# Renaming the per-tile position flags in the feed-forward branch's local attention, beside the token-shift column of the transposed block

A Trainium2 kernel in Tile, reviewed for correctness before it was run.

## The reference

~~~python
import numpy as np
import jax
import jax.numpy as jnp
def _softmax(x, axis=-1):
    return jax.nn.softmax(x, axis=axis)
def _gelu(x):
    return jax.nn.gelu(x, approximate=True)
def _silu(x):
    return jax.nn.silu(x)
def _sigmoid(x):
    return jax.nn.sigmoid(x)
def _layernorm(x, axis=-1, eps=1e-05):
    m = jnp.mean(x, axis=axis, keepdims=True)
    v = jnp.var(x, axis=axis, keepdims=True)
    return (x - m) / jnp.sqrt(v + eps)
def _scatter_add(tgt, idx, src, axis=0):
    return tgt.at[idx].add(src)
def _segment_sum(src, seg, n):
    return jax.ops.segment_sum(src, seg, n)
kernel_name = 'mk_prb_d1_jaxref_r4_3da668'
def setup_inputs(seed: int=0):
    np.random.seed(seed)
    _w = jnp.asarray
    def _L0_attn_setup():
        import jax, jax.numpy as jnp
        import numpy as np
        DIM = 256
        HEADS = 16
        DIM_HEAD = 64
        WINDOW = 64
        NEG = -1000000000.0
        def rms_norm(x, gamma, size):
            nrm = jnp.sqrt(jnp.sum(x * x, axis=-1, keepdims=True))
            return x / jnp.maximum(nrm, 1e-12) * size ** 0.5 * gamma
        def sliding_window_attention(q, k, v, window):
            b, h, S, d = q.shape
            Bk = window
            nb = S // Bk
            qb = q.reshape(b, h, nb, Bk, d)
            kb = k.reshape(b, h, nb, Bk, d)
            vb = v.reshape(b, h, nb, Bk, d)
            k_prev = jnp.pad(kb, ((0, 0), (0, 0), (1, 0), (0, 0), (0, 0)))[:, :, :nb]
            v_prev = jnp.pad(vb, ((0, 0), (0, 0), (1, 0), (0, 0), (0, 0)))[:, :, :nb]
            kctx = jnp.concatenate([k_prev, kb], axis=3)
            vctx = jnp.concatenate([v_prev, vb], axis=3)
            scale = 1.0 / jnp.sqrt(jnp.asarray(d, q.dtype))
            scores = jnp.einsum('bhnqd,bhnkd->bhnqk', qb, kctx) * scale
            qi = jnp.arange(Bk)[:, None]
            kj = jnp.arange(2 * Bk)[None, :]
            diff = Bk + qi - kj
            base = (diff >= 0) & (diff <= window)
            blk = jnp.arange(nb)[:, None, None]
            key_exists = (blk - 1) * Bk + kj[None] >= 0
            mask = base[None] & key_exists
            scores = jnp.where(mask[None, None], scores, NEG)
            attn = jax.nn.softmax(scores, axis=-1)
            out = jnp.einsum('bhnqk,bhnkd->bhnqd', attn, vctx)
            return out.reshape(b, h, S, d)
        key = jax.random.key(seed)
        ks = jax.random.split(key, 6)
        b, S = (2, 1024)
        dim_inner = HEADS * DIM_HEAD
        x = jax.random.normal(ks[0], (b, S, DIM), dtype=jnp.float32)
        gamma = jnp.ones((DIM,), dtype=jnp.float32)
        W_qkv = jax.random.normal(ks[1], (DIM, 3 * dim_inner), dtype=jnp.float32) * 0.02
        W_gates = jax.random.normal(ks[2], (DIM, HEADS), dtype=jnp.float32) * 0.02
        b_gates = jnp.zeros((HEADS,), dtype=jnp.float32)
        W_out = jax.random.normal(ks[3], (dim_inner, DIM), dtype=jnp.float32) * 0.02
        return {'x': x, 'gamma': gamma, 'W_qkv': W_qkv, 'W_gates': W_gates, 'b_gates': b_gates, 'W_out': W_out}
    _L0_attn_in = _L0_attn_setup()
    def _L0_ffn_setup():
        import jax, jax.numpy as jnp
        import numpy as np
        DIM = 256
        DEPTH = 2
        HEADS = 8
        DIM_HEAD = 64
        WINDOW = 128
        INNER = HEADS * DIM_HEAD
        HID = int(DIM * 4 * 2 / 3)
        B, N = (2, 2048)
        QK_SCALE = 8.0
        def shift_token(t):
            t1, t2 = jnp.split(t, 2, axis=-1)
            t2 = jnp.pad(t2, ((0, 0), (1, 0), (0, 0)))[:, :-1]
            return jnp.concatenate([t1, t2], axis=-1)
        def l2norm(t):
            return t / jnp.clip(jnp.linalg.norm(t, axis=-1, keepdims=True), 1e-12)
        def rotate_half(x):
            x1, x2 = jnp.split(x, 2, axis=-1)
            return jnp.concatenate([-x2, x1], axis=-1)
        def rotary_xpos(q, k):
            n = q.shape[-2]
            half_idx = jnp.arange(0, DIM_HEAD, 2, dtype=jnp.float32)
            inv_freq = 1.0 / 10000.0 ** (half_idx / DIM_HEAD)
            t = jnp.arange(n, dtype=jnp.float32)
            freqs = t[:, None] * inv_freq[None, :]
            freqs = jnp.concatenate([freqs, freqs], axis=-1)
            base = (half_idx + 0.4 * DIM_HEAD) / (1.4 * DIM_HEAD)
            power = (t - n // 2) / float(WINDOW // 2)
            scale = base[None, :] ** power[:, None]
            scale = jnp.concatenate([scale, scale], axis=-1)
            cos, sin = (jnp.cos(freqs), jnp.sin(freqs))
            q = q * cos * scale + rotate_half(q) * sin * scale
            k = k * cos / scale + rotate_half(k) * sin / scale
            return (q, k)
        def local_attention(q, k, v):
            b, h, n, d = q.shape
            w = n // WINDOW
            bq = q.reshape(b, h, w, WINDOW, d) * QK_SCALE
            bk = k.reshape(b, h, w, WINDOW, d)
            bv = v.reshape(b, h, w, WINDOW, d)
            def look_around(t):
                p = jnp.pad(t, ((0, 0), (0, 0), (1, 0), (0, 0), (0, 0)))
                return jnp.concatenate([p[:, :, :w], p[:, :, 1:]], axis=3)
            bk, bv = (look_around(bk), look_around(bv))
            bt = jnp.arange(n).reshape(w, WINDOW)
            btp = jnp.pad(bt, ((1, 0), (0, 0)), constant_values=-1)
            btk = jnp.concatenate([btp[:w], btp[1:]], axis=1)
            sim = jnp.einsum('bhwid,bhwjd->bhwij', bq, bk)
            i = bt[:, :, None]
            j = btk[:, None, :]
            mask = (i < j) | (i > j + WINDOW) | (j == -1)
            sim = jnp.where(mask, -jnp.finfo(sim.dtype).max, sim)
            attn = jax.nn.softmax(sim, axis=-1)
            out = jnp.einsum('bhwij,bhwjd->bhwid', attn, bv)
            return out.reshape(b, h, n, d)
        def _layer(x, wqkv, qs, ksc, wo, lg, lb, w1, b1, w2, b2):
            b, n, _ = x.shape
            h = shift_token(x)
            qkv = h @ wqkv
            q, k, v = jnp.split(qkv, 3, axis=-1)
            to_heads = lambda t: t.reshape(b, n, HEADS, DIM_HEAD).transpose(0, 2, 1, 3)
            q, k, v = (to_heads(q), to_heads(k), to_heads(v))
            q = l2norm(q) * qs
            k = l2norm(k) * ksc
            q, k = rotary_xpos(q, k)
            o = local_attention(q, k, v)
            o = o.transpose(0, 2, 1, 3).reshape(b, n, INNER)
            x = x + o @ wo
            h = shift_token(x)
            mu = h.mean(-1, keepdims=True)
            var = h.var(-1, keepdims=True)
            h = (h - mu) / jnp.sqrt(var + 1e-05) * lg + lb
            h = h @ w1 + b1
            a, g = jnp.split(h, 2, axis=-1)
            h = a * jax.nn.gelu(g, approximate=False)
            x = x + h @ w2 + b2
            return x
        key = jax.random.key(seed)
        ks = jax.random.split(key, 6)
        return {'x': jax.random.normal(ks[0], (B, N, DIM), jnp.float32), 'wqkv': jax.random.normal(ks[1], (DEPTH, DIM, 3 * INNER), jnp.float32) * 0.02, 'q_scale': jnp.ones((DEPTH, DIM_HEAD), jnp.float32), 'k_scale': jnp.ones((DEPTH, DIM_HEAD), jnp.float32), 'wo': jax.random.normal(ks[2], (DEPTH, INNER, DIM), jnp.float32) * 0.02, 'ln_g': jnp.ones((DEPTH, DIM), jnp.float32), 'ln_b': jnp.zeros((DEPTH, DIM), jnp.float32), 'w1': jax.random.normal(ks[3], (DEPTH, DIM, 2 * HID), jnp.float32) * 0.02, 'b1': jnp.zeros((DEPTH, 2 * HID), jnp.float32), 'w2': jax.random.normal(ks[4], (DEPTH, HID, DIM), jnp.float32) * 0.02, 'b2': jnp.zeros((DEPTH, DIM), jnp.float32)}
    _L0_ffn_in = _L0_ffn_setup()
    _d = {'L0_attn_x': _L0_attn_in['x'], 'L0_attn_gamma': _L0_attn_in['gamma'], 'L0_attn_W_qkv': _L0_attn_in['W_qkv'], 'L0_attn_W_gates': _L0_attn_in['W_gates'], 'L0_attn_b_gates': _L0_attn_in['b_gates'], 'L0_attn_W_out': _L0_attn_in['W_out'], 'L0_ffn_wqkv': _L0_ffn_in['wqkv'], 'L0_ffn_q_scale': _L0_ffn_in['q_scale'], 'L0_ffn_k_scale': _L0_ffn_in['k_scale'], 'L0_ffn_wo': _L0_ffn_in['wo'], 'L0_ffn_ln_g': _L0_ffn_in['ln_g'], 'L0_ffn_ln_b': _L0_ffn_in['ln_b'], 'L0_ffn_w1': _L0_ffn_in['w1'], 'L0_ffn_b1': _L0_ffn_in['b1'], 'L0_ffn_w2': _L0_ffn_in['w2'], 'L0_ffn_b2': _L0_ffn_in['b2']}
    _x0 = _d['L0_attn_x']
    _d['L0_attn_x'] = jax.random.normal(jax.random.fold_in(jax.random.key(seed), 1), (4, 1024, 256), dtype=_x0.dtype)
    del _x0
    return _d
def reference(L0_attn_x, L0_attn_gamma, L0_attn_W_qkv, L0_attn_W_gates, L0_attn_b_gates, L0_attn_W_out, L0_ffn_wqkv, L0_ffn_q_scale, L0_ffn_k_scale, L0_ffn_wo, L0_ffn_ln_g, L0_ffn_ln_b, L0_ffn_w1, L0_ffn_b1, L0_ffn_w2, L0_ffn_b2):
    def _L0_attn_ref(x, gamma, W_qkv, W_gates, b_gates, W_out):
        import jax, jax.numpy as jnp
        import numpy as np
        DIM = 256
        HEADS = 16
        DIM_HEAD = 64
        WINDOW = 64
        NEG = -1000000000.0
        def rms_norm(x, gamma, size):
            nrm = jnp.sqrt(jnp.sum(x * x, axis=-1, keepdims=True))
            return x / jnp.maximum(nrm, 1e-12) * size ** 0.5 * gamma
        def sliding_window_attention(q, k, v, window):
            b, h, S, d = q.shape
            Bk = window
            nb = S // Bk
            qb = q.reshape(b, h, nb, Bk, d)
            kb = k.reshape(b, h, nb, Bk, d)
            vb = v.reshape(b, h, nb, Bk, d)
            k_prev = jnp.pad(kb, ((0, 0), (0, 0), (1, 0), (0, 0), (0, 0)))[:, :, :nb]
            v_prev = jnp.pad(vb, ((0, 0), (0, 0), (1, 0), (0, 0), (0, 0)))[:, :, :nb]
            kctx = jnp.concatenate([k_prev, kb], axis=3)
            vctx = jnp.concatenate([v_prev, vb], axis=3)
            scale = 1.0 / jnp.sqrt(jnp.asarray(d, q.dtype))
            scores = jnp.einsum('bhnqd,bhnkd->bhnqk', qb, kctx) * scale
            qi = jnp.arange(Bk)[:, None]
            kj = jnp.arange(2 * Bk)[None, :]
            diff = Bk + qi - kj
            base = (diff >= 0) & (diff <= window)
            blk = jnp.arange(nb)[:, None, None]
            key_exists = (blk - 1) * Bk + kj[None] >= 0
            mask = base[None] & key_exists
            scores = jnp.where(mask[None, None], scores, NEG)
            attn = jax.nn.softmax(scores, axis=-1)
            out = jnp.einsum('bhnqk,bhnkd->bhnqd', attn, vctx)
            return out.reshape(b, h, S, d)
        b, S, dim = x.shape
        xn = rms_norm(x, gamma, dim)
        qkv = xn @ W_qkv
        qkv = qkv.reshape(b, S, 3, HEADS, DIM_HEAD)
        q, k, v = [jnp.transpose(t, (0, 2, 1, 3)) for t in (qkv[:, :, 0], qkv[:, :, 1], qkv[:, :, 2])]
        out = sliding_window_attention(q, k, v, WINDOW)
        gates = xn @ W_gates + b_gates
        out = out * jax.nn.sigmoid(jnp.transpose(gates, (0, 2, 1)))[..., None]
        out = jnp.transpose(out, (0, 2, 1, 3)).reshape(b, S, HEADS * DIM_HEAD)
        return out @ W_out
    def _L0_ffn_ref(x, wqkv, q_scale, k_scale, wo, ln_g, ln_b, w1, b1, w2, b2):
        import jax, jax.numpy as jnp
        import numpy as np
        DIM = 256
        DEPTH = 2
        HEADS = 8
        DIM_HEAD = 64
        WINDOW = 128
        INNER = HEADS * DIM_HEAD
        HID = int(DIM * 4 * 2 / 3)
        B, N = (2, 2048)
        QK_SCALE = 8.0
        def shift_token(t):
            t1, t2 = jnp.split(t, 2, axis=-1)
            t2 = jnp.pad(t2, ((0, 0), (1, 0), (0, 0)))[:, :-1]
            return jnp.concatenate([t1, t2], axis=-1)
        def l2norm(t):
            return t / jnp.clip(jnp.linalg.norm(t, axis=-1, keepdims=True), 1e-12)
        def rotate_half(x):
            x1, x2 = jnp.split(x, 2, axis=-1)
            return jnp.concatenate([-x2, x1], axis=-1)
        def rotary_xpos(q, k):
            n = q.shape[-2]
            half_idx = jnp.arange(0, DIM_HEAD, 2, dtype=jnp.float32)
            inv_freq = 1.0 / 10000.0 ** (half_idx / DIM_HEAD)
            t = jnp.arange(n, dtype=jnp.float32)
            freqs = t[:, None] * inv_freq[None, :]
            freqs = jnp.concatenate([freqs, freqs], axis=-1)
            base = (half_idx + 0.4 * DIM_HEAD) / (1.4 * DIM_HEAD)
            power = (t - n // 2) / float(WINDOW // 2)
            scale = base[None, :] ** power[:, None]
            scale = jnp.concatenate([scale, scale], axis=-1)
            cos, sin = (jnp.cos(freqs), jnp.sin(freqs))
            q = q * cos * scale + rotate_half(q) * sin * scale
            k = k * cos / scale + rotate_half(k) * sin / scale
            return (q, k)
        def local_attention(q, k, v):
            b, h, n, d = q.shape
            w = n // WINDOW
            bq = q.reshape(b, h, w, WINDOW, d) * QK_SCALE
            bk = k.reshape(b, h, w, WINDOW, d)
            bv = v.reshape(b, h, w, WINDOW, d)
            def look_around(t):
                p = jnp.pad(t, ((0, 0), (0, 0), (1, 0), (0, 0), (0, 0)))
                return jnp.concatenate([p[:, :, :w], p[:, :, 1:]], axis=3)
            bk, bv = (look_around(bk), look_around(bv))
            bt = jnp.arange(n).reshape(w, WINDOW)
            btp = jnp.pad(bt, ((1, 0), (0, 0)), constant_values=-1)
            btk = jnp.concatenate([btp[:w], btp[1:]], axis=1)
            sim = jnp.einsum('bhwid,bhwjd->bhwij', bq, bk)
            i = bt[:, :, None]
            j = btk[:, None, :]
            mask = (i < j) | (i > j + WINDOW) | (j == -1)
            sim = jnp.where(mask, -jnp.finfo(sim.dtype).max, sim)
            attn = jax.nn.softmax(sim, axis=-1)
            out = jnp.einsum('bhwij,bhwjd->bhwid', attn, bv)
            return out.reshape(b, h, n, d)
        def _layer(x, wqkv, qs, ksc, wo, lg, lb, w1, b1, w2, b2):
            b, n, _ = x.shape
            h = shift_token(x)
            qkv = h @ wqkv
            q, k, v = jnp.split(qkv, 3, axis=-1)
            to_heads = lambda t: t.reshape(b, n, HEADS, DIM_HEAD).transpose(0, 2, 1, 3)
            q, k, v = (to_heads(q), to_heads(k), to_heads(v))
            q = l2norm(q) * qs
            k = l2norm(k) * ksc
            q, k = rotary_xpos(q, k)
            o = local_attention(q, k, v)
            o = o.transpose(0, 2, 1, 3).reshape(b, n, INNER)
            x = x + o @ wo
            h = shift_token(x)
            mu = h.mean(-1, keepdims=True)
            var = h.var(-1, keepdims=True)
            h = (h - mu) / jnp.sqrt(var + 1e-05) * lg + lb
            h = h @ w1 + b1
            a, g = jnp.split(h, 2, axis=-1)
            h = a * jax.nn.gelu(g, approximate=False)
            x = x + h @ w2 + b2
            return x
        for l in range(DEPTH):
            x = _layer(x, wqkv[l], q_scale[l], k_scale[l], wo[l], ln_g[l], ln_b[l], w1[l], b1[l], w2[l], b2[l])
        return x
    x = L0_attn_x
    xn = _layernorm(x, axis=-1)
    x = x + _L0_attn_ref(xn, L0_attn_gamma, L0_attn_W_qkv, L0_attn_W_gates, L0_attn_b_gates, L0_attn_W_out) + _L0_ffn_ref(xn, L0_ffn_wqkv, L0_ffn_q_scale, L0_ffn_k_scale, L0_ffn_wo, L0_ffn_ln_g, L0_ffn_ln_b, L0_ffn_w1, L0_ffn_b1, L0_ffn_w2, L0_ffn_b2)
    return x
_drawn_inputs = setup_inputs
def setup_inputs(seed=0):
    import zlib
    import numpy as np
    out = dict(_drawn_inputs(seed))
    spreads = {'L0_attn_gamma': (1.0, 0.6),
     'L0_attn_b_gates': (0.0, 0.8),
     'L0_ffn_q_scale': (1.0, 0.6),
     'L0_ffn_k_scale': (1.0, 0.6),
     'L0_ffn_ln_g': (1.0, 0.6),
     'L0_ffn_ln_b': (0.0, 2.0),
     'L0_ffn_b1': (0.0, 0.8),
     'L0_ffn_b2': (0.0, 0.365)}
    factors = {'L0_attn_W_qkv': 7.576,
     'L0_attn_W_gates': 8.0,
     'L0_attn_W_out': 7.579,
     'L0_ffn_wqkv': 3.387,
     'L0_ffn_wo': 3.315}
    for name, (base, spread) in spreads.items():
        noise = np.random.default_rng([zlib.crc32(name.encode()), seed]).standard_normal(out[name].shape)
        drawn = base * np.exp(spread * noise) if base else spread * noise
        out[name] = jnp.asarray(drawn.astype(out[name].dtype))
    for name, factor in factors.items():
        out[name] = (out[name] * factor).astype(out[name].dtype)
    return out
~~~

## The kernel before

This version read memory that it had not written, or went out of bounds:

~~~text
RuntimeError: Attempt to read data for sbuf tensor w85_153 (id: 84) accessed memory that's partially uninitialized
~~~

Parts that the change does not touch are left out, as marked.

~~~python
from contextlib import ExitStack
import concourse.bass as bass
import concourse.tile as tile
from concourse import mybir
from concourse._compat import with_exitstack
F32 = mybir.dt.float32
AF = mybir.ActivationFunctionType
ALU = mybir.AluOpType
AX = mybir.AxisListType
PSUM = bass.MemoryType.PSUM
P = 128
BATCH = 4
SEQ = 1024
DIM = 256
NC = DIM // P
TB = 256
NT = TB // P
NBLK = SEQ // TB
D = 64
HA = 16
PA = HA // 2
INA = HA * D
WA = 64
GA = 4
DEPTH = 2
HB = 8
PB = HB // 2
INB = HB * D
WB = 3 * D
HID = 682
NM = -(-HID // P)
TAIL = HID - (NM - 1) * P
EPS = 1e-5
BIG = 3.0e38
UNIT = NC * (TB + 1) + 2
N_UNIT = 92
N_GE = 4
N_SMALL = 40
LAG = 2
# ... lines 40 to 45 left out
class Op:
    __slots__ = (
        "us", "fn", "bufs", "fresh", "mode", "rank", "lat", "left", "ready", "users", "done",
        "start", "end", "eng", "name", "n",
    )
class Plan:
    LAT = {"PE": 0.25, "DVE": 0.3, "ACT": 0.3, "POOL": 0.3, "SP": 2.0}
    SLACK = {"DVE": 1.2, "POOL": 1.2}
    SWITCH = {"PE": 0.1, "ACT": 1.4}
    TURN = {"PE": 10.0, "ACT": 40.0}
    IDLE = 300.0
    LOOK = 200.0
# ... lines 58 to 62 left out
    def buf(self, kind):
        return Buf(kind)
    def op(self, us, fn, r=(), w=(), a=(), mode=None, lat=None, name=""):
        o = Op()
        o.us, o.fn, o.mode, o.lat, o.name = us, fn, mode, lat, name
        o.rank, o.n = self.rank, len(self.ops)
        if "PE" in us:
            self.rank += us["PE"]
        o.users, o.done, o.ready = [], False, 0.0
        deps = set()
# ... lines 73 to 90 left out
    def run(self):
# ... lines 92 to 95 left out
        def enter(o):
            for e in o.us:
                waiting[e].append(o)
        for o in self.ops:
            if not o.left:
                enter(o)
        oldest, out = 0, []
# ... lines 103 to 116 left out
        while len(out) < len(self.ops):
# ... lines 118 to 121 left out
            for e in engines:
                picks = []
                for o in waiting[e]:
# ... lines 125 to 129 left out
                    t = max(t, at[e])
                    turn = o.mode is not None and mode[e] is not None and o.mode != mode[e]
                    if turn and e in self.SWITCH:
                        t += self.SWITCH[e]
                    score = o.rank + self.IDLE * (t - at[e]) + (self.TURN[e] if turn else 0.0)
# ... lines 135 to 144 left out
            t, _, e, o = best
            for other in o.us:
                waiting[other].remove(o)
            o.done, o.start, o.end, o.eng = True, t, t + o.us[e] * self.SLACK.get(e, 1.0), e
            at[e] = o.end
            mode[e] = o.mode or mode[e]
            for b in o.bufs:
# ... lines 152 to 158 left out
                b.end = max(b.end, o.end)
                if not b.left and b.slot is not None:
                    self.free[b.kind].append([b.end + 0.1, b.slot[1]])
            give = o.end + (self.LAT[e] if o.lat is None else o.lat)
            for u in o.users:
                u.ready = max(u.ready, give)
                u.left -= 1
                if not u.left:
                    enter(u)
            out.append(o)
# ... lines 169 to 198 left out
):
# ... lines 200 to 202 left out
    const = ctx.enter_context(tc.tile_pool(name="const", bufs=1))
    work = ctx.enter_context(tc.tile_pool(name="work", bufs=1))
    psum = ctx.enter_context(tc.tile_pool(name="psum", bufs=1, space=PSUM))
    dram = ctx.enter_context(tc.tile_pool(name="dram", bufs=1, space=bass.MemoryType.DRAM))
    plan = Plan(
        {
            "w": [work.tile([P, UNIT], F32, name=f"w{n}") for n in range(N_UNIT)],
            "g": [work.tile([P, TB], F32, name=f"g{n}") for n in range(N_GE)],
            "s": [work.tile([P, 32], F32, name=f"s{n}") for n in range(N_SMALL)],
            "ps": [psum.tile([P, 512], F32, name=f"ps{n}") for n in range(8)],
# ... lines 213 to 216 left out
    def fixed(shape, name):
        return Buf(None, const.tile(shape, F32, name=name))
    def load(dst, src, b, us=2.3, eng="SP"):
        op({eng: 0.3}, lambda e: queue(e).dma_start(dst, src), a=(b,), lat=us, name="load")
    def queue(e):
        return {"SP": nc.sync, "ACT": nc.scalar, "POOL": nc.gpsimd}[e]
    blocks = [(b, g) for b in range(BATCH) for g in range(NBLK)]
    xs = {}
    def load_x(n):
# ... lines 226 to 242 left out
    load(gam.t, gamma.rearrange("(c p) -> p c", p=P), gam, eng="ACT")
    def unit(pieces, us=2.3):
        u = buf("w")
        for n, (to, m, of) in enumerate(pieces):
            def bring(e, to=to, m=m, of=of):
                nc.sync.dma_start(u.t[:, to : to + m], of)
            op({"SP": m / 465}, bring, a=(u,), lat=us, name="weights")
        return u
    def attention_weights(n):
# ... lines 252 to 275 left out
    for l in range(DEPTH):
        load(b2r[l].t, b2[l].partition_broadcast(P), b2r[l])
    mask_b = fixed([P, 2, 2, WB], "mask_b")
    load(mask_b.t, mask_b_d, mask_b)
    carried = [
        [Buf(None, dram.tile([P, NT * DIM], F32, name=f"c{k}_{n}")) for n in range(len(blocks))]
# ... lines 282 to 295 left out
    COPY = {256: (0.27, 0.342), 384: (0.375, 0.475), 512: (0.485, 0.608)}
# ... lines 297 to 304 left out
    def whole(b):
        return lambda: b.t[:, :512]
    def transposes(pairs, bank, r, name, us=0.437):
        def fn(e):
            for o, i in pairs():
                nc.tensor.transpose(o, i, ident.t)
        op({"PE": us}, fn, r=(*r, ident), w=(bank,), mode="full", name=name)
    lw = {}
    def load_layer(l):
# ... lines 314 to 341 left out
        for k, (n, c) in enumerate((n, c) for n in range(2) for c in range(NC)):
            def last(e, n=n, c=c):
                at = c * P + n * P // 2
                nc.sync.dma_start(
                    e1.t[:, at : at + TAIL], w1[l, rows(c), n * HID + full : (n + 1) * HID]
                )
            op({"SP": 0.45}, last, **({"a": (e1,)} if k else {"w": (e1,)}), name="weights")
        w["w2"] = [
            unit([(j * DIM, DIM, w2[l, rows(2 * k + j), :]) for j in range(2)]) for k in range(2)
# ... lines 351 to 363 left out
        w["b1"] = bb = const.tile([P, 2, NM], F32, name=f"b1{l}")
        w["v"] = v = const.tile([P, 2, NC], F32, name=f"v{l}")
# ... lines 366 to 378 left out
    scs = [const.tile([P, 2, D], F32, name=f"sc{k}") for k in range(2)]
# ... lines 380 to 412 left out
    def first_attention(n, before):
# ... lines 414 to 418 left out
        X = lambda: v2(xb, NT, DIM)
# ... lines 420 to 470 left out
        H = lambda c, i: hT.t[:, c * TB + i * P : c * TB + (i + 1) * P]
# ... lines 472 to 536 left out
        if fk is None:
            fk = [buf("w") for _ in range(PA // GA)]
            for f in fk:
# ... lines 540 to 542 left out
                )
        fk_next = [buf("w") if g < NBLK - 1 else None for _ in range(PA // GA)]
        oTs = [[None, None] for _ in range(NT)]
        for q4 in range(PA // GA):
            qd, kd = [], []
            for d in range(GA // 2):
                duo = q4 * (GA // 2) + d
                for wn, to in ((0, qd), (1, kd)):
                    pq, u = buf("ps"), buf("w")
                    W = (b_wq, b_wk)[wn][q4]
# ... lines 553 to 578 left out
            for i in range(NT):
                pss = [buf("ps") for _ in range(2)]
                def scores(e, pss=pss, i=i, qd=qd, kd=kd, f=fk[q4]):
                    for u in range(GA):
                        for blk in range(2):
                            at = i * P + blk * WA
                            for j in range(2):
                                r = slice(j * D, (j + 1) * D)
                                nc.tensor.matmul(
                                    pss[j].t[blk * WA : (blk + 1) * WA, u * P : (u + 1) * P],
                                    v2(qd[u // 2], 2, TB)[r, u % 2, at : at + WA],
                                    v2(kd[u // 2], 2, TB)[r, u % 2, at - WA : at + WA]
                                    if at else v2(f, GA, P)[r, u, :],
                                    start=True, stop=True,
                                )
                op({"PE": 0.88}, scores, r=(*qd, *kd, *(() if i else (fk[q4],))), w=pss, mode="rc", name="sa")
                sTs = []
                for j in range(2):
                    s, sm, pp, sT = buf("w"), buf("s"), buf("ps"), buf("w")
                    mk = mask_a.t[:, int(g == 0 and i == 0)]
                    def least(e, s=s, sm=sm, ps=pss[j], mk=mk):
                        for u in range(GA):
                            at = slice(u * P, (u + 1) * P)
                            nc.vector.tensor_tensor_reduce(
                                s.t[:, at], ps.t[:, at], mk, -1.0 / D**0.5, BIG,
                                ALU.add, ALU.min, sm.t[:, u : u + 1],
                            )
                    op({"DVE": 0.85}, least, r=(pss[j], mask_a), w=(s, sm), name="min")
                    def expo(e, s=s, sm=sm):
                        for u in range(GA):
                            at = slice(u * P, (u + 1) * P)
                            nc.scalar.activation(
                                s.t[:, at], s.t[:, at], AF.Exp, bias=sm.t[:, u : u + 1],
                                scale=-1.0, accum_out=sm.t[:, GA + u : GA + u + 1],
                            )
                    op({"ACT": 1.55}, expo, w=(s, sm), mode="exp", name="exp")
                    op(
                        {"DVE": 0.16},
                        lambda e, sm=sm: nc.vector.reciprocal(
                            sm.t[:, 2 * GA : 3 * GA], sm.t[:, GA : 2 * GA]
                        ),
                        w=(sm,),
                    )
                    def weigh(e, s=s, sm=sm, q4=q4, i=i, j=j):
                        for u in range(GA):
                            at = slice(u * P, (u + 1) * P)
                            h = i * HA + 2 * (q4 * GA + u) + j
                            nc.gpsimd.tensor_scalar(
                                s.t[:, at], s.t[:, at], sm.t[:, 2 * GA + u : 2 * GA + u + 1],
                                gate.t[:, h : h + 1], ALU.mult, ALU.mult,
                            )
                    op({"POOL": 1.72}, weigh, r=(sm, gate), w=(s,), name="weigh")
                    transposes(
                        lambda pp=pp, s=s: [
                            (pp.t[:, u * P : (u + 1) * P], s.t[:, u * P : (u + 1) * P])
                            for u in range(GA)
                        ],
                        pp, (s,), "sT",
                    )
                    move(whole(sT), whole(pp), 512, r=(pp,), w=(sT,))
                    sTs.append(sT)
                po, oT = buf("ps"), buf("w")
                def attend(e, po=po, sTs=sTs, q4=q4, i=i):
                    for u in range(GA):
                        for blk, v in enumerate((vss[i][q4], vts[i][q4])):
                            for j in range(2):
                                h = 2 * u + j
                                at = slice(u * P + blk * WA, u * P + (blk + 1) * WA)
                                nc.tensor.matmul(
                                    po.t[j * D : (j + 1) * D, at],
                                    v.t[:, h * D : (h + 1) * D], sTs[j].t[:, at],
                                    start=True, stop=True,
                                )
                op(
                    {"PE": 0.94}, attend, r=(*sTs, vss[i][q4], vts[i][q4]), w=(po,), mode="c",
                    name="oa",
                )
                move(whole(oT), whole(po), 512, r=(po,), w=(oT,))
                oTs[i][q4] = oT
        before["fk"] = fk_next
        op(
            {"POOL": 1.3},
            lambda e: nc.gpsimd.tensor_tensor(
                X(), X(), b2r[DEPTH - 1].t.unsqueeze(1).to_broadcast([P, NT, DIM]), ALU.add
            ),
            r=(b2r[DEPTH - 1],), w=(xb,), name="x+b2",
        )
        for i in range(NT):
            pr = buf("ps")
            def project_out(e, pr=pr, i=i):
                for p in range(PA):
                    u = p % GA
                    nc.tensor.matmul(
                        pr.t[:, :DIM], oTs[i][p // GA].t[:, u * P : (u + 1) * P],
                        v2(b_wout[p // 2], 2, DIM)[:, p % 2, :], start=(p == 0), stop=(p == PA - 1),
                    )
            op({"PE": 3.5}, project_out, r=(*oTs[i], *b_wout), w=(pr,), mode="full", name="pr")
            def add(e, pr=pr, i=i):
                nc.vector.tensor_tensor(X()[:, i, :], pr.t[:, :DIM], X()[:, i, :], ALU.add)
            op({"DVE": 0.345}, add, r=(pr,), w=(xb,), name="acc")
        store(carried[DEPTH][n], xb, n)
    def layer(l, n, before):
        b, g = blocks[n]
        w = lw[l]
        xb, pt, y = buf("w"), buf("ps"), buf("w")
        fetch(carried[l][n], xb)
        transposes(
            lambda: [
                (
                    pt.t[:, c * TB + i * P : c * TB + (i + 1) * P],
                    xb.t[:, i * DIM + c * P : i * DIM + (c + 1) * P],
                )
                for i in range(NT) for c in range(NC)
            ],
            pt, (xb,), "lift",
        )
        move(
            lambda: v2(y, NC, TB + 1)[:, :, 1:], lambda: v2(pt, NC, TB), 512, r=(pt,), a=(y,),
            name="lift",
        )
        first = TB + 1
        if g:
            y_old = before["y"]
            op(
                {"POOL": 0.18},
                lambda e: nc.gpsimd.tensor_copy(
                    y.t[:, first : first + 1], y_old.t[:, first + TB : first + TB + 1]
                ),
                r=(y_old,), a=(y,),
            )
        else:
            op(
                {"POOL": 0.1},
                lambda e: nc.gpsimd.memset(y.t[:, first : first + 1], 0.0), a=(y,),
            )
        before["y"] = y
        y2 = buf("w")
        for i in range(NT):
            ti = g * NT + i
            cos, sin = turn[0, ti // 4], turn[1, ti // 4]
            ps = [buf("ps") for _ in range(3)]
            for m in range(3):
                def project(e, m=m, p=ps[m], i=i):
                    for c in range(NC):
                        at = 1 + c * TB + i * P
                        nc.tensor.matmul(
                            p.t, y.t[:, at : at + P], w["wqkv"][m][c].t[:, :512],
                            start=(c == 0), stop=(c == NC - 1),
                        )
                op({"PE": 1.72}, project, r=(y, *w["wqkv"][m]), w=(ps[m],), mode="full", name="qkvb")
            vt = buf("w")
            raw = [buf("w") for _ in range(2)]
            for m in range(2):
                move(whole(raw[m]), whole(ps[m]), 512, r=(ps[m],), w=(raw[m],))
            move(whole(vt), whole(ps[2]), 512, r=(ps[2],), w=(vt,))
            first, last = g == 0 and i == 0, g == NBLK - 1 and i == NT - 1
            kx, vs, vt_old = before.get("kv", (None, None, vt))
            if first:
                kx, vs = [buf("w") for _ in range(2)], buf("w")
                op({"POOL": 0.3}, lambda e, s=vs: nc.gpsimd.memset(s.t[:D, :512], 0.0), a=(vs,))
            kx_next, vs_next = [] if last else [buf("w") for _ in range(2)], buf("w")
            for to, of, b_ in ((D, 0, vs), (0, D, vs_next)):
                op(
                    {"SP": 0.55},
                    lambda e, to=to, of=of, s=b_, f=vt: nc.sync.dma_start(
                        s.t[to : to + D, :512], f.t[of : of + D, :512]
                    ),
                    r=(vt,), a=(b_,), name="vs",
                )
            before["kv"] = (kx_next, vs_next, vt)
            nrm, rn = buf("s"), buf("s")
            for m in range(2):
                sq = buf("w")
                op(
                    {"ACT": 0.536},
                    lambda e, sq=sq, m=m, raw=raw: nc.scalar.activation(
                        sq.t[:, :512], raw[m].t[:, :512], AF.Square
                    ),
                    r=(raw[m],), w=(sq,), name="sq",
                )
                op(
                    {"DVE": 0.595},
                    lambda e, sq=sq, m=m, nrm=nrm: nc.vector.tensor_reduce(
                        nrm.t[:, m * HB : (m + 1) * HB], v2(sq, HB, D), AX.X, ALU.add
                    ),
                    r=(sq,), a=(nrm,), name="ss",
                )
            op(
                {"DVE": 0.18},
                lambda e, nrm=nrm: nc.vector.tensor_scalar_max(
                    nrm.t[:, : 2 * HB], nrm.t[:, : 2 * HB], 1e-24
                ),
                w=(nrm,),
            )
            op(
                {"POOL": 3.2},
                lambda e, nrm=nrm, rn=rn: rsqrt(rn.t[:, : 2 * HB], nrm.t[:, : 2 * HB]),
                r=(mhalf, nrm), w=(rn,), name="rn",
            )
            op(
                {"DVE": 0.18},
                lambda e, rn=rn: nc.vector.tensor_scalar_mul(rn.t[:, :HB], rn.t[:, :HB], -1.0),
                w=(rn,),
            )
            for m in range(2):
                rot, rc, pT = buf("w"), buf("w"), buf("ps")
                def swap(e, rot=rot, m=m, raw=raw, ti=ti, sin=sin):
                    for u in range(2):
                        to, of = slice(u * 32, u * 32 + 32), slice(32 - u * 32, 64 - u * 32)
                        nc.gpsimd.tensor_tensor(
                            v2(rot, HB, D)[:, :, to], v2(raw[m], HB, D)[:, :, of],
                            v3(sin, 4, 2, D)[:, ti % 4, m, to].unsqueeze(1).to_broadcast([P, HB, D // 2]),
                            ALU.mult,
                        )
                op({"POOL": 1.38}, swap, r=(raw[m], sin), w=(rot,), name="rot")
                op(
                    {"DVE": 0.61},
                    lambda e, rc=rc, m=m, raw=raw, ti=ti, cos=cos: nc.vector.tensor_tensor(
                        v2(rc, HB, D), v2(raw[m], HB, D),
                        v3(cos, 4, 2, D)[:, ti % 4, m].unsqueeze(1).to_broadcast([P, HB, D]), ALU.mult,
                    ),
                    r=(raw[m], cos), w=(rc,), name="cos",
                )
                op(
                    {"DVE": 0.61},
                    lambda e, rc=rc, rot=rot: nc.vector.tensor_tensor(
                        rc.t[:, :512], rc.t[:, :512], rot.t[:, :512], ALU.add
                    ),
                    r=(rot,), w=(rc,), name="add",
                )
                if m:
                    op(
                        {"DVE": 0.61},
                        lambda e, rc=rc, rn=rn: nc.vector.tensor_tensor(
                            v2(rc, HB, D), v2(rc, HB, D),
                            rn.t[:, HB : 2 * HB].unsqueeze(2).to_broadcast([P, HB, D]), ALU.mult,
                        ),
                        r=(rn,), w=(rc,), name="kn",
                    )
                transposes(
                    lambda pT=pT, rc=rc: [
                        (pT.t[:, p * P : (p + 1) * P], rc.t[:, p * P : (p + 1) * P])
                        for p in range(PB)
                    ],
                    pT, (rc,), "qkT",
                )
                if m == 0:
                    qT = buf("w")
                    move(whole(qT), whole(pT), 512, r=(pT,), w=(qT,))
                    continue
                for us, at in ((kx, P), (kx if first else kx_next, 0)):
                    for hf, u in enumerate(us):
                        move(
                            lambda u=u, at=at: v2(u, 2, 2 * P)[:, :, at : at + P],
                            lambda pT=pT, hf=hf: v2(pT, PB, P)[:, 2 * hf : 2 * hf + 2, :],
                            256, r=(pT,), a=(u,),
                        )
            if first and not last:
                for hf, u in enumerate(kx_next):
                    move(
                        lambda u=u: v2(u, 2, 2 * P)[:, :, :P],
                        lambda pT=pT, hf=hf: v2(pT, PB, P)[:, 2 * hf : 2 * hf + 2, :],
                        256, r=(pT,), a=(u,),
                    )
            pss = [[buf("ps") for _ in range(2)] for _ in range(2)]
            def scores(e, pss=pss, qT=qT, kx=kx):
                for hf in range(2):
                    for u in range(2):
                        for blk in range(2):
                            at = (2 * hf + u) * P + blk * D
                            for j in range(2):
                                r = slice(j * D, (j + 1) * D)
                                parts = ((2 * P, 0, P), (WB, P, D)) if u else ((0, 0, WB),)
                                for to, of, m in parts:
                                    of += blk * D
                                    nc.tensor.matmul(
                                        pss[hf][j].t[blk * D : (blk + 1) * D, to : to + m],
                                        qT.t[r, at : at + D],
                                        v2(kx[hf], 2, 2 * P)[r, u, of : of + m],
                                        start=True, stop=True,
                                    )
            op(
                {"PE": 1.35}, scores, r=(qT, *kx), w=(*pss[0], *pss[1]), mode="rc", name="sb",
            )
            mk = lambda u, first=first: mask_b.t[:, int(first), u, :]
            sTs = [[], []]
            for hf in range(2):
                for j in range(2):
                    s, sm, pp, sT = buf("w"), buf("s"), buf("ps"), buf("w")
                    def least(e, s=s, sm=sm, ps=pss[hf][j], hf=hf, j=j, rn=rn, mk=mk):
                        for u in range(2):
                            h = 4 * hf + 2 * u + j
                            nc.vector.tensor_tensor_reduce(
                                v2(s, 2, WB)[:, u], v2(ps, 2, WB)[:, u],
                                mk(u), rn.t[:, h : h + 1], BIG,
                                ALU.add, ALU.min, sm.t[:, u : u + 1],
                            )
                    op({"DVE": 0.69}, least, r=(pss[hf][j], mask_b, rn), w=(s, sm), name="min")
                    def expo(e, s=s, sm=sm):
                        for u in range(2):
                            nc.scalar.activation(
                                v2(s, 2, WB)[:, u], v2(s, 2, WB)[:, u], AF.Exp,
                                bias=sm.t[:, u : u + 1], scale=-1.0,
                                accum_out=sm.t[:, 2 + u : 3 + u],
                            )
                    op({"ACT": 0.89}, expo, w=(s, sm), mode="exp", name="exp")
                    op(
                        {"DVE": 0.16},
                        lambda e, sm=sm: nc.vector.reciprocal(sm.t[:, 4:6], sm.t[:, 2:4]),
                        w=(sm,),
                    )
                    def weigh(e, s=s, sm=sm):
                        for u in range(2):
                            nc.gpsimd.tensor_scalar(
                                v2(s, 2, WB)[:, u], v2(s, 2, WB)[:, u],
                                sm.t[:, 4 + u : 5 + u], 1.0, ALU.mult, ALU.mult,
                            )
                    op({"POOL": 0.9}, weigh, r=(sm,), w=(s,), name="weigh")
                    transposes(
                        lambda pp=pp, s=s: [
                            (pp.t[:, k * P : (k + 1) * P], s.t[:, k * P : (k + 1) * P])
                            for k in range(3)
                        ],
                        pp, (s,), "sT", us=0.33,
                    )
                    move(
                        lambda sT=sT: sT.t[:, : 3 * P], lambda pp=pp: pp.t[:, : 3 * P], 384,
                        r=(pp,), w=(sT,),
                    )
                    sTs[hf].append(sT)
            po, oT = [buf("ps") for _ in range(2)], buf("w")
            def attend(e, po=po, sTs=sTs, vs=vs, vs_next=vs_next, vt=vt, vt_old=vt_old):
                def to(hf, u, blk, j):
                    at = hf * P + blk * D
                    return po[u].t[j * D : (j + 1) * D, at : at + D]
                def head(hf, u, j):
                    h = 4 * hf + 2 * u + j
                    return slice(h * D, (h + 1) * D)
                for hf in range(2):
                    for u in range(2):
                        for blk, v in enumerate((vt_old, vs)):
                            at = 2 * u * P + blk * D
                            for j in range(2):
                                nc.tensor.matmul(
                                    to(hf, u, blk, j), v.t[:, head(hf, u, j)],
                                    sTs[hf][j].t[:, at : at + D],
                                    start=(hf == 0 and blk == 0), stop=False,
                                )
                for hf in range(2):
                    for blk in range(2):
                        at = P + blk * D
                        for u in range(2):
                            r = slice(u * D, (u + 1) * D)
                            v = vt if u == blk else vs if u else vs_next
                            for j in range(2):
                                nc.tensor.matmul(
                                    to(hf, u, blk, j), v.t[r, head(hf, u, j)],
                                    sTs[hf][j].t[r, at : at + D],
                                    start=False, stop=(hf == 1 and blk == 1),
                                )
            op(
                {"PE": 1.8}, attend, r=(*sTs[0], *sTs[1], vt, vt_old, vs, vs_next), w=po, mode="c",
                name="ob",
            )
            for u in range(2):
                move(
                    lambda oT=oT, u=u: v3(oT, 2, 2, P)[:, :, u, :],
                    lambda po=po, u=u: v2(po[u], 2, P), 256, r=(po[u],), a=(oT,),
                )
            pw = buf("ps")
            def project_out(e, pw=pw, oT=oT):
                for p in range(PB):
                    nc.tensor.matmul(
                        pw.t[:, :DIM], oT.t[:, p * P : (p + 1) * P], v2(w["wo"][p // 2], 2, DIM)[:, p % 2, :],
                        start=(p == 0), stop=(p == PB - 1),
                    )
            op({"PE": 1.76}, project_out, r=(oT, *w["wo"]), w=(pw,), mode="full", name="pw")
            op(
                {"DVE": 0.345},
                lambda e, pw=pw, i=i: nc.vector.tensor_tensor(
                    v3(y2, 2, NT, P)[:, :, i, :], v2(pw, 2, P), v3(xb, NT, 2, P)[:, i], ALU.add
                ),
                r=(pw, xb), a=(y2,), name="y2",
            )
        yield
        sh = buf("w")
        S = lambda: v2(sh, NT, P)
        y2_old = before.get("y2")
        def shift(e):
            nc.sync.dma_start(S()[0:1, 1, :], v3(y2, 2, NT, P)[P - 1 :, 1, 0, :])
            for lo, hi in ((0, P - 16), (P - 16, P - 1)):
                nc.sync.dma_start(S()[lo + 1 : hi + 1], v3(y2, 2, NT, P)[lo:hi, 1])
        if g:
            op(
                {"SP": 0.5},
                lambda e: nc.sync.dma_start(
                    S()[0:1, 0, :], v3(y2_old, 2, NT, P)[P - 1 :, 1, NT - 1, :]
                ),
                r=(y2_old,), a=(sh,), name="sh",
            )
        else:
            op({"POOL": 0.2}, lambda e: nc.gpsimd.memset(S()[0:1, 0, :], 0.0), a=(sh,))
        op({"SP": 1.2}, shift, r=(y2,), a=(sh,), lat=2.4, name="sh")
        before["y2"] = y2
        rest = buf("w")
        if l == DEPTH - 1:
            accb = buf("w")
            fetch(carried[DEPTH][n], accb)
            to, tob = (lambda: v3(accb, NT, 2, P)), accb
        else:
            to = lambda: (
                b2r[l].t.rearrange("p (h f) -> p h f", h=2).unsqueeze(1)
                .to_broadcast([P, NT, 2, P])
            )
            tob = b2r[l]
        op(
            {"POOL": 1.3},
            lambda e: nc.gpsimd.tensor_tensor(
                v3(rest, NT, 2, P), v3(y2, 2, NT, P).rearrange("p h i f -> p i h f"), to(), ALU.add
            ),
            r=(y2, tob), w=(rest,), name="rest",
        )
        st = buf("s")
        st_at = lambda i, h: st.t[:, (2 * i + h) * 6 : (2 * i + h) * 6 + 6]
        mean = lambda i: st.t[:, 24 + 2 * i : 25 + 2 * i]
        rstd = lambda i: st.t[:, 30 + i : 31 + i]
        def stats(e, h):
            for i in range(NT):
                of = v3(y2, 2, NT, P)[:, 0, i, :] if h == 0 else S()[:, i, :]
                nc.vector.bn_stats(st_at(i, h), of)
            if h:
                for i in range(NT):
                    nc.vector.bn_aggr(
                        st.t[:, 24 + 2 * i : 26 + 2 * i], st.t[:, 12 * i : 12 * i + 12]
                    )
                var = st.t[:, 24:28].rearrange("p (i s) -> p i s", i=NT)[:, :, 1]
                nc.vector.tensor_scalar_add(st.t[:, 28:30], var, EPS)
        op({"DVE": 0.345}, lambda e: stats(e, 0), r=(y2,), w=(st,), name="bn")
        op({"DVE": 0.95}, lambda e: stats(e, 1), r=(sh,), w=(st,), name="bn")
        op({"POOL": 0.71}, lambda e: rsqrt(st.t[:, 30:32], st.t[:, 28:30]), r=(mhalf,), w=(st,))
# ... lines 1019 to 1055 left out
        for m in range(NM):
            tail = m == NM - 1
            k = TAIL if tail else P
            pf, ge = buf("ps"), buf("g")
            us = (w["w1e"],) if tail else (w["w1"][0, m][0], w["w1"][1, m][0])
            def up(e, pf=pf, m=m, tail=tail):
                for n_ in (0,) if tail else (1, 0):
# ... lines 1063 to 1072 left out
            op(
                {"PE": 0.86 if tail else 1.72}, up, r=(d, *us), w=(pf,),
                mode="full", name="up",
            )
# ... lines 1077 to 1121 left out
    for n in range(len(blocks)):
        if n % NBLK == 0:
            before = {}
        if n == 3:
# ... lines 1126 to 1133 left out
    for l in range(DEPTH):
        if l:
            load_rotation(l)
        for n in range(len(blocks)):
            if n % NBLK == 0:
                before = {}
            if l == 0 and n == len(blocks) // 2:
                load_layer(1)
            begun.append(layer(l, n, before))
# ... lines 1143 to 1147 left out
def _constants():
# ... lines 1149 to 1151 left out
    def half_tiles():
        c, r = np.arange(WB)[None, :], p % D
        at = (c >= r) & (c <= r + P)
        first = at & (c >= np.where(p >= D, D, P))
        m = np.where(np.stack([at, first], 1), f(0), f(-1e30)).astype(f)
        return np.stack([m, np.roll(m, D, 2)], 2)
    def block_band():
        c, r = np.arange(2 * WA)[None, :], p % WA
        at = (c >= r) & (c <= r + WA)
        first = at & ((p >= WA) | (c >= WA))
        return np.where(np.stack([at, first], 1), f(0), f(-1e30)).astype(f)
    half = np.arange(0, D, 2, dtype=f)
    inv_freq = f(1) / f(10000) ** (half / f(D))
# ... lines 1165 to 1174 left out
    return {
        "ident": np.eye(P, dtype=f),
        "mask_a": block_band(),
        "mask_b": half_tiles(),
        "cos": laid([np.concatenate([cos * s, cos * s], 1) for s in ways]),
        "sin": laid([np.concatenate([-sin * s, sin * s], 1) for s in ways]),
    }
_INS = [
# ... lines 1183 to 1186 left out
_OUTS = [((BATCH, SEQ, DIM), "float32")]
def kernel(**inputs):
# ... lines 1189 to 1196 left out
    args = [
        nc.dram_tensor(n, a.shape, _mybir.dt.from_np(a.dtype), kind="ExternalInput").ap()
        for n, a in given.items()
    ]
    for i, (shape, dtype) in enumerate(_OUTS):
        dt = _mybir.dt.from_np(_np.dtype(dtype))
        args.append(nc.dram_tensor(f"out_{i}_dram", shape, dt, kind="ExternalOutput").ap())
# ... lines 1204 to 1209 left out
~~~

## The change

Each block of the layer branch is transposed into `y`, whose second channel chunk carries one extra leading column so that a projection reading from `1 + c * TB + i * P` sees the second half of the channels shifted by one token. The column at `first = TB + 1` is filled on POOL, from the previous block's last token or with zero at the start of a sequence. Operations are recorded as closures and emitted later by the plan. The flags for the first and last tile of a sequence are therefore now called `opens` and `closes`, so that `first` keeps its column meaning when the closures run.

~~~diff
--- before.py
+++ after.py
@@ -730,14 +730,14 @@
             raw = [buf("w") for _ in range(2)]
             for m in range(2):
                 move(whole(raw[m]), whole(ps[m]), 512, r=(ps[m],), w=(raw[m],))
             move(whole(vt), whole(ps[2]), 512, r=(ps[2],), w=(vt,))
-            first, last = g == 0 and i == 0, g == NBLK - 1 and i == NT - 1
+            opens, closes = g == 0 and i == 0, g == NBLK - 1 and i == NT - 1
             kx, vs, vt_old = before.get("kv", (None, None, vt))
-            if first:
+            if opens:
                 kx, vs = [buf("w") for _ in range(2)], buf("w")
                 op({"POOL": 0.3}, lambda e, s=vs: nc.gpsimd.memset(s.t[:D, :512], 0.0), a=(vs,))
-            kx_next, vs_next = [] if last else [buf("w") for _ in range(2)], buf("w")
+            kx_next, vs_next = [] if closes else [buf("w") for _ in range(2)], buf("w")
             for to, of, b_ in ((D, 0, vs), (0, D, vs_next)):
                 op(
                     {"SP": 0.55},
                     lambda e, to=to, of=of, s=b_, f=vt: nc.sync.dma_start(
@@ -825,16 +825,16 @@
                 if m == 0:
                     qT = buf("w")
                     move(whole(qT), whole(pT), 512, r=(pT,), w=(qT,))
                     continue
-                for us, at in ((kx, P), (kx if first else kx_next, 0)):
+                for us, at in ((kx, P), (kx if opens else kx_next, 0)):
                     for hf, u in enumerate(us):
                         move(
                             lambda u=u, at=at: v2(u, 2, 2 * P)[:, :, at : at + P],
                             lambda pT=pT, hf=hf: v2(pT, PB, P)[:, 2 * hf : 2 * hf + 2, :],
                             256, r=(pT,), a=(u,),
                         )
-            if first and not last:
+            if opens and not closes:
                 for hf, u in enumerate(kx_next):
                     move(
                         lambda u=u: v2(u, 2, 2 * P)[:, :, :P],
                         lambda pT=pT, hf=hf: v2(pT, PB, P)[:, 2 * hf : 2 * hf + 2, :],
@@ -859,9 +859,9 @@
                                     )
             op(
                 {"PE": 1.35}, scores, r=(qT, *kx), w=(*pss[0], *pss[1]), mode="rc", name="sb",
             )
-            mk = lambda u, first=first: mask_b.t[:, int(first), u, :]
+            mk = lambda u, opens=opens: mask_b.t[:, int(opens), u, :]
             sTs = [[], []]
             for hf in range(2):
                 for j in range(2):
                     s, sm, pp, sT = buf("w"), buf("s"), buf("ps"), buf("w")
~~~

## The check

The check is the build for the chip, then a run in the instruction-level simulator with its race detector on. The run must end, and the outputs must be finite and agree with the reference within bounds. The ways it can end:

A. it passes
B. a data race: two accesses to the same memory (SBUF, PSUM or DRAM) that nothing orders, a PSUM bank conflict among them
C. a semaphore race: a wait that different increments can meet, or an increment or clear that is not ordered with a wait and can change what the wait sees
D. deadlock or hang: instructions wait on each other for ever, whether the build finds the cycle, the simulator stops, or the run times out
E. NaN or inf turns up in an output or on the way
F. wrong values: finite, but they differ from the reference by more than the check allows
G. a read of memory that was never written or still holds another tile's data, or an access out of bounds
H. the build refuses the kernel: no space, an operand or instruction that the hardware rules do not allow, or a check of the builder such as low-precision accumulation
I. the chip stops the program with an error

## The review, before the run

**What the old names did.** `layer` sets `first = TB + 1` (257). Two POOL lambdas use it without binding it: `y.t[:, first : first + 1]` in the copy and in the memset. The plan calls them after `layer` has run on, and the old `first, last = g == 0 and i == 0, ...` had by then rebound the name to a bool. On the last trip `i` is 1, so `first` was False and the lambdas wrote column 0. Column 257 stayed unwritten. In a `w` slot not filled there before, that gives the reported partially uninitialised read; in a used slot it gives stale data.

**After the rename.** In the visible code `first` is assigned once per call.
- `v2(y, NC, TB + 1)[:, :, 1:]` writes columns 1..256 and 258..513, and the carry writes 257.
- `project` reads 1..128 and 129..256 for chunk 0, and 257..384 and 385..512 for chunk 1. All are written, and column 0 is never read.
- The carry source is `first + TB` = 513, the last token of chunk 1 in `y_old`. It fits in UNIT = 516.
- The move and the carry are both `a=(y,)`. Every project has `r=(y, ...)`, and `r=(y_old,)` keeps the old slot alive.

**Completeness of the rename.** All visible uses moved: the `kx`/`vs` setup, the `[] if closes` choice, the `kx if opens else kx_next` loop, the extra copy and `mk`, which binds `opens=opens`. A leftover `first` in the hidden tail of `layer` would now mean 257, and a leftover `last` would be undefined. Neither flag has an obvious use after the `i` loop.

**Other late bindings.** `project`, `swap`, `least`, `expo`, `weigh`, `scores`, `attend` and `project_out` bind the names that vary. `to` is bound in the `vs` DMAs and later becomes a lambda used by `rest`. It is safe unless hidden lines reassign it.

**Key buffers.** At the opening tile `kx` gets the current keys at P and at 0, and `kx_next` gets them in the extra block. Later tiles take 0..127 from the previous trip and 128..255 from this one. At the closing tile `kx_next` is empty and nothing needs it. The reads `[0:192]` and `[64:256]` are covered.

**Value buffers.** `vs` rows 0..63 come from the memset or the previous trip's DMA, and rows 64..127 from this trip. `vs_next` is read only in rows 0..63, already written, and it exists at the closing tile too.

**Masks.** For `u` = 1 the scores lie as the last 64 keys, then the first 128. `np.roll(m, D, 2)` matches. The opening mask needs c ≥ 128 for block 0 and c ≥ 64 for block 1, which hides the filler keys.

**PSUM.** In `attend` the two starting matmuls per bank lie on different partition halves. Later matmuls without start find clear bits in their columns and overwrite, then the second pass adds. This agrees with the Trainium skill's "PSUM — Partial Sum Buffer" on clearing per bank and quadrant. Row tiles go to separate banks: `po[u]` in the second pass and `pss[hf][j]` in the scores.

**Shift before the norm.** `sh` row 0 comes from the previous block or zero and from tile 0. The two DMA ranges cover rows 1..127.

**Build, order and space.** Only offsets of one-column POOL operands change. The old version already built and simulated up to the bad read. Tile orders the new column accesses, and no slot or bank count changes.

**Numerics.** A masked score is -1e30 times a negative inverse norm, hence large and positive. The minimum ignores it and the exponential gives 0.

**Least trust.** The hidden normalisation and gated FFN, especially `w1e`. Its pieces fill 42 of each 64 columns, so the gaps need an earlier fill if the tail matmul spans them. The first piece being `w` and the rest `a` suggests such a fill. The old failure may have hidden later faults there.

Chances: A 0.76, B 0.03, C 0.01, D 0.02, E 0.02, F 0.08, G 0.06, H 0.01, I 0.01.

Forecast: A.

## The result

The version passed the check.

## Why

**The two runs decide.** The earlier version stopped on a read of `w85_153` that was "partially uninitialized". The changed version passed. The diff changes only names, so the cause lies in which value a name holds when a closure runs.

**What the name held.** `first = TB + 1` gives 257. The POOL lambdas write `y.t[:, first : first + 1]` and take `first` from the enclosing `layer`, with no default to freeze it. In the old text the tile loop rebound it with `first, last = g == 0 and i == 0, ...`. After the trip with `i` = 1 it was False in every block. A closure run after that wrote column 0, and the copy took column 256 instead of 513.

**What was then missing.** `v2(y, NC, TB + 1)[:, :, 1:]` fills columns 1 to 256 and 258 to 513. In the code shown, only the POOL op fills 257. `project` with `c` = 1 and `i` = 0 reads 257 to 384, so in a slot not filled there before it met an unwritten column. Column 0 is read by no `project`, so the stray write did nothing useful.

**Why it holds now.** No visible line of `layer` rebinds `first`. The copy moves column 513 of `y_old` to 257, and the memset does the same place at `g` = 0. Move and carry are declared `a=(y,)`, `project` is declared `r=(y, ...)`, and Tile orders the real accesses. 513 is inside `UNIT` = 516.

**Small slips that would have broken it (not run).**
- `if first:` left behind: 257 is true, so every trip would take a new `kx` and `vs` and lose the previous tile's keys and the half of its values carried in the old `vs` (`vt_old` would stay).
- `kx if first else kx_next` left behind: the head of `kx_next` would go unwritten on later trips, and current keys would overwrite the old ones in `kx`.
- `int(first)` left in `mk`: index 257 on an axis of size 2.
- `closes` missed at `if opens and not closes`: an undefined name.

**Other risky places the pass covers.** In `attend`, `start=(hf == 0 and blk == 0)` gives each bank one start per partition half. Later columns find clear bits and overwrite, and the second pass adds, as the Trainium skill's "PSUM — Partial Sum Buffer" describes. A start on `blk` = 1 as well would clear bits that the second pass needs, and sums would be lost. The values line up: `vs` holds the previous tile's second half and the current first half, and `vs_next` supplies rows 0 to 63 with the current second half.

**Not settled.** The message does not say which instruction read `w85_153`. That it was `project` is inferred from the column count. The pass does not show how near the outputs lie to the bounds. How the tail weights `w1e` get their unfilled columns, or avoid reading them, stands in lines left out; the pass shows only that the simulator found no fault there.

## On a chip

The pass leaves the chip's own exponential open: the Trainium skill's "ScalarE: Activation LUTs" gives errors for `exp` of up to 165 units in the last place measured on [1, 2) and up to 187 computed from the tables over [-10, 10], and nothing shown says how closely the simulator follows that or how much room the outputs have. No chip run is shown.

## The review in hindsight

The review was right. The step that decided it: "The plan calls them after `layer` has run on, and the old `first, last = g == 0 and i == 0, ...` had by then rebound the name to a bool." It then counted columns, found 257 as the only gap between the lifted ranges, and matched that gap with the read by `project` and with the earlier message.

It also checked that every visible use was renamed, which is where a rename can fail, and looked for the same late binding in `to`. Its place of least trust, `w1e`, did not fail in the run; the lines that would have closed that doubt are left out above.

## What to carry to other kernels

Where operations are recorded as closures and emitted later, list every free name in each closure and look for a later rebinding in the same function; bind it with a default or give it a name of its own. After a rename, check every old use, since a leftover may still be a valid name with another value: here 257 would count as true. A carried column that only one small operation writes deserves its own count: list the columns the bulk move fills, and see who fills the rest.
